# A change to a kernel

A Trainium2 kernel in Tile for eight cores. Each change is traced through the code before it is run; then its result is given, and at the end why.

## The inputs

From the reference program:

~~~python
kernel_name = 'mk_xattn_seq_d1_seqx_r2_a74199'
~~~

The reference program's inputs, by name, type and shape, before any split over the cores:

~~~text
x: bfloat16 [2, 2048, 640]
ctx_2048: bfloat16 [2, 77, 1024]
fside_Bx4x4_0: bfloat16 [2, 4, 4]
L0_xattn_w_q: bfloat16 [640, 640]
L0_xattn_w_k: bfloat16 [1024, 640]
L0_xattn_w_v: bfloat16 [1024, 640]
L0_xattn_w_k_ip: bfloat16 [1024, 640]
L0_xattn_w_v_ip: bfloat16 [1024, 640]
L0_xattn_w_out: bfloat16 [640, 640]
L0_xattn_b_out: bfloat16 [640]
~~~

## The kernel

This version passes the check below.

~~~python
import numpy as np
from concourse import mybir, bass
from concourse.libnrt import get_dma_mask_from_physical
import concourse.libnrt as libnrt
from concourse.kernels.custom_comms.mesh import tile_mesh_allgather_device
BF = mybir.dt.bfloat16
F32 = mybir.dt.float32
I32 = mybir.dt.int32
SAFE_LOG = 40.0
ALU = mybir.AluOpType
ACTF = mybir.ActivationFunctionType
AX = mybir.AxisListType.X
def input_shard_spec():
    heads = (None, ("core_b", "hbm"))
    return {
        "x": ("core_a", ("core_b", "hbm"), None),
        "ctx_2048": ("core_a", None, None),
        "fside_Bx4x4_0": ("core_a", None, None),
        "L0_xattn_w_k": heads,
        "L0_xattn_w_v": heads,
        "L0_xattn_w_k_ip": heads,
        "L0_xattn_w_v_ip": heads,
    }
def phys(logical, arm):
    return libnrt.logical_to_physical_core_id(logical, arm.pa.node_id, trn_type="TRN2")
def popcount(v):
    return bin(v).count("1")
def correction_weights():
    w = np.zeros((128, 5, 77), np.float32)
    for i in range(4):
        for g in range(5):
            w[32 * i + g, g, 0:69] = -1.0
            w[32 * i + 5 + g, g, 69:77] = -1.0
            for base, value in ((10, -9984.0), (15, -16.0)):
                for m in range(4):
                    w[32 * i + base + m, g, 73 + m] = value
                w[32 * i + base + 4, g, 69:73] = value
    return w
def kernel(tc, ins, outs):
    nc = tc.nc
    bf_np = mybir.dt.np(BF)
    x, out = ins["x"], outs[0]
    ctx, bbox = ins["ctx_2048"], ins["fside_Bx4x4_0"]
    wk, wv = ins["L0_xattn_w_k"], ins["L0_xattn_w_v"]
    wki, wvi = ins["L0_xattn_w_k_ip"], ins["L0_xattn_w_v_ip"]
    wq, wout, bout = ins["L0_xattn_w_q"], ins["L0_xattn_w_out"], ins["L0_xattn_b_out"]
    ov = out.rearrange("b (q s) d -> s (b q) d", q=4)
    POOL, SP = mybir.EngineType.Pool, mybir.EngineType.SP
    ident_d = nc.inline_tensor(np.eye(128, dtype=np.float32).astype(bf_np), name="ident_d")
    cw_d = nc.inline_tensor(correction_weights().astype(bf_np), name="cw_d")
    rows = np.arange(128)
    pos = np.zeros((4, 128, 8), np.float32)
    pos[:, :, 0] = ((rows % 64).astype(np.float32) / np.float32(63))[None]
    for q in range(4):
        for c in range(4):
            pos[q, :, 1 + c] = (8 * q + 2 * c + rows // 64).astype(np.float32) / np.float32(31)
    pos[:, 0:69, 5] = 1.0
    pos[:, 69:77, 6] = 1.0
    pos_d = nc.inline_tensor(pos, name="pos_d")
    PE, ACT, DVE = mybir.EngineType.PE, mybir.EngineType.Activation, mybir.EngineType.DVE
    units = [(0, 128), (128, 128), (256, 128), (384, 64), (448, 64)]
    NU = len(units)
    chunks = [(u, 0, 640) for u in range(NU - 1)] + [(NU - 1, 0, 320), (NU - 1, 320, 320)]
    NC = len(chunks)
    SEM_K, SEM_V, SEM_F = NC, NC + 1, NC + 2
    def groups(u):
        return ((0, 2), (2, 2), (4, 1)) if units[u][1] == 128 else ((0, 4), (4, 1))
    def rounds(u):
        return ((0, 4), (4, 1)) if units[u][1] == 128 else ((0, 5),)
    first_record = np.cumsum([0] + [len(groups(u)) for u in range(NU)])
    NR = int(first_record[-1])
    with tc.sbuf_pool(name="sb", bufs=1) as sb, tc.psum_pool(name="psS", bufs=1) as psS, \
            tc.psum_pool(name="psW", bufs=4) as psW, tc.sbuf_pool(name="wk", bufs=2) as work:
        xs = sb.tile([128, 3, 640], BF, name="xs")
        xl = sb.tile([64, 2, 640], BF, name="xl")
        chk = sb.tile([128, 2, NR], F32, name="chk")
        good = sb.tile([128, 2 * NR], BF, name="good")
        good1 = sb.tile([128, 2], BF, name="good1")
        flag = sb.tile([1, 16], I32, name="flag")
        flags = sb.tile([1, 8, 16], I32, name="flags")
        any_bad = sb.tile([1, 1], I32, name="any_bad")
        wqs = sb.tile([128, 5, 640], BF, name="wqs")
        wos = sb.tile([128, 5, 640], BF, name="wos")
        ctxs = sb.tile([77, 1024], BF, name="ctxs")
        wkv = sb.tile([128, 4, 8, 160], BF, name="wkv")
        ident = sb.tile([128, 128], BF, name="ident")
        cw = sb.tile([128, 5, 77], BF, name="cw")
        posn = sb.tile([128, 8], F32, name="posn")
        bb = sb.tile([128, 16], BF, name="bb")
        bb32 = sb.tile([128, 4, 4], F32, name="bb32")
        brow = sb.tile([128, 640], BF, name="brow")
        warm_in = sb.tile([128, 512], BF, name="warm_in")
        nc.vector.memset(warm_in[:], 0.0)
        nc.vector.memset(good1[:], 1.0)
        nc.vector.memset(flag[:], 0)
        nc.scalar.dma_start(out=ident[:], in_=ident_d[:, :])
        pid = nc.scalar.partition_id()
        nc.scalar.dma_start(out=bb[:], in_=bbox.rearrange("o m k -> o (m k)").broadcast_to([128, 16]))
        nc.scalar.dma_start(out=posn[:], in_=pos_d[bass.ds(pid % 4, 1), :, :].rearrange("o p c -> p (o c)"))
        nc.scalar.dma_start(out=cw[:], in_=cw_d[:, :, :])
        nc.scalar.preload_act_table_set("natural_log_exp_and_others")
        def load_context_weight(n, w):
            nc.sync.dma_start(out=wkv[:, n], in_=w.rearrange("(p j) n -> p j n", j=8))
        nc.sync.dma_start(out=ctxs[:], in_=ctx[0])
        nc.sync.dma_start(out=xs[:, 0], in_=x[0, 0:128])
        nc.sync.dma_start(out=wqs[:], in_=wq.rearrange("(k p) n -> p k n", p=128))
        load_context_weight(0, wki)
        load_context_weight(1, wk)
        nc.sync.dma_start(out=xs[:, 1:3], in_=x[0, 128:384].rearrange("(c p) d -> p c d", p=128))
        load_context_weight(2, wvi)
        load_context_weight(3, wv)
        nc.sync.dma_start(out=xl[:], in_=x[0, 384:512].rearrange("(c p) d -> p c d", p=64))
        def x_rows(u):
            return xs[:, u, :] if u < 3 else xl[:, u - 3, :]
        ctxT = sb.tile([128, 8, 77], BF, name="ctxT")
        ctxI = sb.tile([128, 8, 77], BF, name="ctxI")
        kown = sb.tile([77, 160], BF, name="kown")
        vown = sb.tile([77, 2, 160], BF, name="vown")
        ktown = sb.tile([32, 5, 77], BF, name="ktown")
        kT = sb.tile([128, 5, 77], BF, name="kT")
        vt = sb.tile([77, 640], BF, name="vt")
        vi = sb.tile([77, 640], BF, name="vi")
        xT = sb.tile([128, 5, 512], BF, name="xT")
        qT = sb.tile([128, 5, 512], BF, name="qT")
        inx = sb.tile([128, 2, 4], F32, name="inx")
        iny = sb.tile([128, 2, 4, 4], F32, name="iny")
        ins_ = sb.tile([128, 4, 4], F32, name="ins_")
        mk = sb.tile([128, 4, 5], F32, name="mk")
        cm = sb.tile([128, 4, 4, 32], BF, name="cm")
        corr = sb.tile([128, 512], BF, name="corr")
        cmask = sb.tile([128, 512], BF, name="cmask")
        xb = sb.tile([128, NU, 640], F32, name="xb")
        onest = sb.tile([77, 2, 32], BF, name="onest")
        oT = sb.tile([128, 5, 512], BF, name="oT")
        alls = [sb.tile([units[u][1], 8, n], BF, name=f"all{u}_{n0}") for u, n0, n in chunks]
        nc.gpsimd.memset(ctxI[:], 0.0)
        nc.gpsimd.memset(cm[:], 0.0)
        def copy(engine, o, i):
            (nc.scalar.copy if engine is ACT else nc.vector.tensor_copy)(o, i)
        def warm(n):
            o = psW.tile([128, 512], F32, name="warm_out", tag="w")
            for _ in range(n):
                nc.tensor.matmul(o[:], lhsT=warm_in[:, 0:128], rhs=warm_in[:], start=True, stop=True)
        def ctx_transposed():
            cv = ctxs[:].rearrange("t (p j) -> t j p", j=8)
            for j0 in (0, 4):
                tp = psW.tile([128, 4, 128], BF, name="tp", tag="w")
                for j in range(4):
                    nc.tensor.transpose(tp[:, j, 0:77], cv[:, j0 + j, :], ident[0:77, 0:77])
                copy(DVE, ctxT[:, j0:j0 + 4, :], tp[:, :, 0:77])
                copy(ACT, ctxI[:, j0:j0 + 4, 69:77], tp[:, :, 69:77])
        def project_context(s):
            o = psW.tile([128, 160], F32, name="kv", tag="w")
            for j in range(8):
                nc.tensor.matmul(o[0:77, :], lhsT=ctxI[:, j, :], rhs=wkv[:, s, j, :], start=j == 0, stop=False)
            for j in range(8):
                nc.tensor.matmul(o[0:69, :], lhsT=ctxT[:, j, 0:69], rhs=wkv[:, s + 1, j, :], start=False, stop=j == 7)
            return o
        def x_transposed(u, engine):
            r0, n = units[u]
            tp = psW.tile([128, 5, n], BF, name="tpx", tag="w")
            for k in range(5):
                nc.tensor.transpose(tp[:, k, :], x_rows(u)[:, 128 * k:128 * k + 128], ident[0:n, 0:n])
            copy(engine, xT[:, :, r0:r0 + n], tp[:])
        def masks():
            nc.vector.tensor_copy(bb32[:].rearrange("p m k -> p (m k)"), bb[:])
            nc.vector.tensor_scalar(out=inx[:, 0], in0=bb32[:, :, 0], scalar1=posn[:, 0:1], scalar2=None, op0=ALU.is_le)
            nc.vector.tensor_scalar(out=inx[:, 1], in0=bb32[:, :, 2], scalar1=posn[:, 0:1], scalar2=None, op0=ALU.is_ge)
            yv = posn[:, 1:5][:, :, None].broadcast_to([128, 4, 4])
            nc.vector.tensor_tensor(out=iny[:, 0], in0=bb32[:, None, :, 1].broadcast_to([128, 4, 4]), in1=yv, op=ALU.is_le)
            nc.vector.tensor_tensor(out=iny[:, 1], in0=bb32[:, None, :, 3].broadcast_to([128, 4, 4]), in1=yv, op=ALU.is_ge)
            nc.vector.tensor_tensor(out=inx[:, 0], in0=inx[:, 0], in1=inx[:, 1], op=ALU.mult)
            nc.vector.tensor_tensor(out=iny[:, 0], in0=iny[:, 0], in1=iny[:, 1], op=ALU.mult)
            nc.vector.tensor_copy(onest[:, 0, :], posn[0:77, 5:6].broadcast_to([77, 32]))
            nc.vector.tensor_tensor(out=ins_[:], in0=iny[:, 0], in1=inx[:, 0:1, :].broadcast_to([128, 4, 4]), op=ALU.mult)
            nc.vector.tensor_copy(onest[:, 1, :], posn[0:77, 6:7].broadcast_to([77, 32]))
            nc.vector.tensor_scalar(out=mk[:, :, 0:4], in0=ins_[:], scalar1=-1.0, scalar2=1.0, op0=ALU.mult, op1=ALU.add)
            nc.vector.tensor_reduce(out=mk[:, :, 4], in_=ins_[:], axis=AX, op=ALU.max)
            for lo in (10, 15):
                nc.vector.tensor_copy(cm[:, :, :, lo:lo + 5], mk[:][:, :, None, :].broadcast_to([128, 4, 4, 5]))
        def mask_transposed():
            tm = psW.tile([128, 4, 128], BF, name="tm", tag="w")
            for c in range(4):
                nc.tensor.transpose(tm[:, c, :], cm[:, c].rearrange("p i s -> p (i s)"), ident[:])
            nc.vector.tensor_copy(cmask[:], tm[:].rearrange("p c r -> p (c r)"))
        def queries(u):
            r0, n = units[u]
            cs = slice(r0, r0 + n)
            for g0, ng in rounds(u):
                qp = psW.tile([128, ng, n], F32, name="qp", tag="w")
                for g in range(ng):
                    for k in range(5):
                        nc.tensor.matmul(qp[:, g, :], lhsT=wqs[:, k, 128 * (g0 + g):128 * (g0 + g) + 128], rhs=xT[:, k, cs],
                                         start=k == 0, stop=k == 4)
                copy(DVE, qT[:, g0:g0 + ng, cs], qp[:])
        def row_scores(c):
            cs = slice(128 * c, 128 * c + 128)
            sm = [psS.tile([128, 2, 512], F32, name=f"sm{a}", tag=f"s{a}") for a in range(2)]
            for i in range(4):
                rs = slice(32 * i, 32 * i + 32)
                nc.tensor.matmul(sm[i // 2][:, i % 2, 0:385], lhsT=cmask[rs, cs], rhs=cw[rs].rearrange("p g t -> p (g t)"),
                                 start=True, stop=False, tile_position=(32 * i, 0))
            for g in range(5):
                for i in range(4):
                    rs = slice(32 * i, 32 * i + 32)
                    nc.tensor.matmul(sm[i // 2][:, i % 2, 77 * g:77 * g + 77], lhsT=qT[rs, g, cs], rhs=kT[rs, g, :],
                                     start=False, stop=g == 4, tile_position=(32 * i, 0))
            return sm
        def row_maxima(c, sm):
            for a in range(2):
                v = sm[a][:, :, 0:385].rearrange("p i (g t) -> p i g t", g=5)
                nc.vector.tensor_reduce(out=cm[:, c, 2 * a:2 * a + 2, 0:5], in_=v[:, :, :, 0:69], axis=AX, op=ALU.max)
                nc.vector.tensor_reduce(out=cm[:, c, 2 * a:2 * a + 2, 5:10], in_=v[:, :, :, 69:77], axis=AX, op=ALU.max)
        def corrections(c):
            cs = slice(128 * c, 128 * c + 128)
            t = psS.tile([128, 128], BF, name="t", tag="s0")
            nc.tensor.transpose(t[:], cm[:, c].rearrange("p i s -> p (i s)"), ident[:])
            nc.vector.tensor_copy(corr[:, cs], t[:])
        def key_scores(u, P, g0, ng, mask):
            r0, n = units[u]
            cs = slice(r0, r0 + n)
            st = [psS.tile([128, 2, 512], F32, name=f"st{a}", tag=f"s{a}") for a in range(2)]
            for g in range(g0, g0 + ng):
                for w, first in ((kT, True), (cw, False)):
                    for i in range(4):
                        rs = slice(32 * i, 32 * i + 32)
                        nc.tensor.matmul(st[i // 2][0:77, i % 2, n * (g - g0):n * (g - g0) + n], lhsT=w[rs, g, :],
                                         rhs=qT[rs, g, cs] if first else mask[rs, cs],
                                         start=first, stop=not first, tile_position=(32 * i, 0))
            for a in range(2):
                nc.scalar.activation(P[:, 2 * a:2 * a + 2, g0:g0 + ng, :],
                                     st[a][0:77, :, 0:n * ng].rearrange("p i (g r) -> p i g r", g=ng), ACTF.Exp)
        def weighted(u, P, g0, ng):
            n = units[u][1]
            kk = (69, 77)
            if 2 * ng * n == 512:
                d2 = psW.tile([128, 2, ng, n], F32, name="d2", tag="w")
                o2 = psW.tile([128, 2, ng, n], F32, name="o2", tag="w")
            else:
                do = psW.tile([128, 2, 2, ng, n], F32, name="do", tag="w")
                d2, o2 = do[:, 0], do[:, 1]
            for t in range(2):
                for i in range(4):
                    nc.tensor.matmul(d2[32 * i:32 * i + 32, t], lhsT=onest[0:kk[t], t, :], rhs=P[0:kk[t], i, g0:g0 + ng, :],
                                     start=True, stop=True, tile_position=(0, 32 * i))
            for t, v in ((0, vt), (1, vi)):
                for g in range(ng):
                    for i in range(4):
                        hd = 4 * (g0 + g) + i
                        nc.tensor.matmul(o2[32 * i:32 * i + 32, t, g, :], lhsT=v[0:kk[t], 32 * hd:32 * hd + 32],
                                         rhs=P[0:kk[t], i, g0 + g, :], start=True, stop=True, tile_position=(0, 32 * i))
            rd = work.tile([128, 2, ng, n], F32, name="rd", tag=f"rd{g0}")
            ld = work.tile([128, 2, ng, n], F32, name="ld", tag=f"ld{g0}")
            nc.scalar.activation(ld[:], d2[:, :, :, :], ACTF.Ln)
            nc.scalar.activation(rd[:], ld[:], ACTF.Exp, scale=-1.0)
            return u, g0, ng, o2, rd, ld
        def normalize(u, g0, ng, o2, rd, ld):
            r0, n = units[u]
            on = work.tile([128, 2, ng, n], BF, name="on", tag=f"on{g0}")
            nc.vector.tensor_tensor(out=on[:], in0=o2[:, :, :, :], in1=rd[:], op=ALU.mult)
            nc.vector.tensor_tensor(out=oT[:, g0:g0 + ng, r0:r0 + n], in0=on[:, 0], in1=on[:, 1], op=ALU.add)
        def record_range(u, g0, ng, o2, rd, ld):
            r = int(first_record[u]) + [g for g, _ in groups(u)].index(g0)
            nc.vector.tensor_reduce(out=chk[:, :, r], in_=ld[:].rearrange("p t g r -> p t (g r)"), axis=AX,
                                    op=ALU.max, apply_absolute_value=True)
        def out_matmuls(u):
            r0, n = units[u]
            ops = [psW.tile([128, 320], F32, name="op", tag="w") for _ in range(2)]
            for g in range(5):
                for h in range(2):
                    nc.tensor.matmul(ops[h][0:n, :], lhsT=oT[:, g, r0:r0 + n], rhs=wos[:, g, 320 * h:320 * h + 320],
                                     start=g == 0, stop=g == 4)
            return ops
        def add_residual(o, u, ops, h):
            n = units[u][1]
            nc.vector.tensor_tensor(out=o, in0=ops[h][0:n, :], in1=xb[0:n, u, 320 * h:320 * h + 320], op=ALU.add)
        def project_out(cc, u):
            ops = out_matmuls(u)
            last = u == NU - 1
            for h in range(2):
                k = u + h if last else u
                n0 = 320 * h - chunks[k][1]
                add_residual(alls[k][:, 0, n0:n0 + 320], u, ops, h)
                if last:
                    deliver(cc, k)
            if not last:
                deliver(cc, u)
        def deliver(cc, k):
            u, n0, cols = chunks[k]
            r0, n = units[u]
            a = alls[k]
            for arm in tc.SwitchCoreId(engines=[POOL, SP], n=256):
                r = arm.logical % 8
                base = arm.logical - r
                p0 = phys(base, arm)
                if r == 0:
                    tot = sum(popcount(get_dma_mask_from_physical(phys(base + s, arm), p0)) for s in range(1, 8))
                    cc.wait_inc(cc.sems[k], tot, acquire=[a[:]])
                    nc.sync.dma_start(out=ov[r0:r0 + n, :, n0:n0 + cols], in_=a[:])
                else:
                    cc.remote_dma(a[:, r, :], a[:, 0, :], remote_sem=cc.sems[k], pid=p0 % 8,
                                  routing_id=arm.pa.rid,
                                  dma_engine_mask=get_dma_mask_from_physical(phys(arm.logical, arm), p0))
        def exchange(cc, sem, parts):
            for arm in tc.SwitchCoreId(engines=[POOL], n=256):
                r = arm.logical % 8
                base, q = arm.logical - r, r % 4
                transfers = []
                for t in range(4):
                    p = phys(base + r - q + t, arm)
                    transfers.append(bass.RemoteDMATransfer(dma_engine_mask=0x000f << (4 * t), pieces=[
                        ([bass.Src(a)], [bass.Dst(b, rid=arm.pa.rid, pnc=p % 8, write_sem=cc.sems[sem].sem)])
                        for a, b in parts(q)]))
                cc.remote_dma_fused(transfers)
        def k_pieces(q):
            for j in range(5):
                g, i = divmod(5 * q + j, 4)
                yield ktown[:, j, :], kT[32 * i:32 * i + 32, g, :]
        def v_pieces(q):
            yield vown[:, 0, :], vt[:, 160 * q:160 * q + 160]
            yield vown[:, 1, :], vi[:, 160 * q:160 * q + 160]
        with tc.collective(replica_groups=[list(range(8))],
                           shared_outs=[kT[:], vt[:], vi[:], flags[:]] + [a[:] for a in alls], sems=NC + 3) as cc, \
                tc.manual_schedule(engines={PE, ACT, DVE, POOL}):
            warm(5)
            ctx_transposed()
            x_transposed(0, DVE)
            warm(4)
            queries(0)
            ko = project_context(0)
            nc.scalar.activation(kown[:], ko[0:77, :], ACTF.Copy, scale=float(32 ** -0.5))
            kt_ps = psW.tile([32, 5, 128], BF, name="kt_ps", tag="w")
            for g in range(5):
                nc.tensor.transpose(kt_ps[:, g, 0:77], kown[:, 32 * g:32 * g + 32], ident[0:77, 0:77])
            nc.scalar.copy(ktown[:], kt_ps[:, :, 0:77])
            exchange(cc, SEM_K, k_pieces)
            cc.wait_inc(cc.sems[SEM_K], 16, acquire=[kT[:]])
            x_transposed(1, ACT)
            masks()
            nc.vector.memset(wos[:, 0, 0:1], 0.0)
            nc.vector.memset(brow[:, 0:1], 0.0)
            nc.sync.dma_start(out=wos[:], in_=wout.rearrange("(g p) n -> p g n", p=128))
            nc.sync.dma_start(out=brow[:], in_=bout[None, :].broadcast_to([128, 640]))
            queries(1)
            mask_transposed()
            pending = []
            for u in range(NU):
                P = work.tile([77, 4, 5, units[u][1]], BF, name="P", tag="P")
                rs = rounds(u)
                key_scores(u, P, *rs[0], cmask)
                if u == 0:
                    vo = project_context(2)
                    for t in range(2):
                        nc.vector.tensor_scalar(out=vown[:, t, :], in0=vo[0:77, :], scalar1=posn[0:77, 5 + t:6 + t], scalar2=None, op0=ALU.mult)
                    exchange(cc, SEM_V, v_pieces)
                    cc.wait_inc(cc.sems[SEM_V], 16, acquire=[vt[:], vi[:]])
                    for w in range(NU):
                        n = units[w][1]
                        nc.gpsimd.tensor_tensor(out=xb[0:n, w, :], in0=x_rows(w), in1=brow[0:n, :], op=ALU.add)
                    for w in range(2, NU):
                        x_transposed(w, ACT)
                for p in pending:
                    normalize(*p)
                if u + 2 < NU:
                    queries(u + 2)
                elif u == NU - 2:
                    warm(4)
                if u:
                    project_out(cc, u - 1)
                    for p in pending:
                        record_range(*p)
                if len(rs) == 2:
                    key_scores(u, P, *rs[1], cmask)
                pending = [weighted(u, P, g0, ng) for g0, ng in groups(u)]
            warm(4)
            for p in pending:
                normalize(*p)
            project_out(cc, NU - 1)
            for p in pending:
                record_range(*p)
            nc.vector.tensor_scalar(out=good[:], in0=chk[:].rearrange("p t n -> p (t n)"), scalar1=SAFE_LOG, scalar2=None, op0=ALU.is_le)
            nc.vector.tensor_reduce(out=good1[:, 0:1], in_=good[:], axis=AX, op=ALU.min)
            count = psW.tile([1, 1], F32, name="count", tag="w")
            nc.tensor.matmul(count[:], lhsT=good1[:, 0:1], rhs=good1[:, 1:2], start=True, stop=True)
            nc.vector.tensor_scalar(out=flag[:, 0:1], in0=count[:], scalar1=128.0, scalar2=None, op0=ALU.not_equal)
            cc.remote_dma_broadcast_einops(flags[:], flag[:], remote_sem=cc.sems[SEM_F], repeat="R p f -> S p R f")
            cc.wait_inc(cc.sems[SEM_F], 16, acquire=[flags[:]])
            nc.vector.tensor_reduce(out=any_bad[:], in_=flags[:, :, 0], axis=AX, op=ALU.max)
        bad = nc.values_load(any_bad[:], min_val=0, max_val=1)
        with tc.If(bad != 0, preferred_fallthrough_block=False):
            for c in range(4):
                sm = row_scores(c)
                row_maxima(c, sm)
                corrections(c)
            for u in range(NU):
                r0, n = units[u]
                P = work.tile([77, 4, 5, n], BF, name="P", tag="P")
                for g0, ng in rounds(u):
                    key_scores(u, P, g0, ng, corr)
                for g0, ng in groups(u):
                    normalize(*weighted(u, P, g0, ng))
                ops = out_matmuls(u)
                mine = work.tile([n, 640], BF, name="mine", tag="mine")
                every = work.tile([n, 8, 640], BF, name="every", tag="every")
                for h in range(2):
                    add_residual(mine[:, 320 * h:320 * h + 320], u, ops, h)
                tile_mesh_allgather_device(tc, every[:], mine[:], "R p f -> S p R f", replica_groups=[list(range(8))])
                nc.sync.dma_start(out=ov[r0:r0 + n], in_=every[:])
~~~

## The check

Each version is built for the chip and then run in the instruction-level simulator with its race detector on. The run must end, and the outputs must be finite and agree with the reference within bounds. A version can fail by a data race, a semaphore race, a deadlock, NaN or inf, wrong values, a read of memory that it has not written, or a refusal by the build. The simulator fills memory that was never written with NaN and refuses most reads of bytes that still belong to an earlier tile. Tile gives a tile its slot at its first write; tiles of one tag take their slots in the order in which the code first writes them, while other ready work may be reordered; a deadlock over slots is found when the kernel is built.

## Change 1, to the kernel above

~~~diff
--- before.py
+++ after.py
@@ -58,7 +58,7 @@
     pos[:, 69:77, 6] = 1.0
     pos_d = nc.inline_tensor(pos, name="pos_d")
     PE, ACT, DVE = mybir.EngineType.PE, mybir.EngineType.Activation, mybir.EngineType.DVE
-    units = [(0, 128), (128, 128), (256, 128), (384, 64), (448, 64)]
+    units = [(0, 128), (128, 128), (256, 128), (384, 128)]
     NU = len(units)
     chunks = [(u, 0, 640) for u in range(NU - 1)] + [(NU - 1, 0, 320), (NU - 1, 320, 320)]
     NC = len(chunks)
@@ -67,13 +67,16 @@
         return ((0, 2), (2, 2), (4, 1)) if units[u][1] == 128 else ((0, 4), (4, 1))
     def rounds(u):
         return ((0, 4), (4, 1)) if units[u][1] == 128 else ((0, 5),)
-    first_record = np.cumsum([0] + [len(groups(u)) for u in range(NU)])
-    NR = int(first_record[-1])
+    NR = 2 + len(groups(NU - 1))
     with tc.sbuf_pool(name="sb", bufs=1) as sb, tc.psum_pool(name="psS", bufs=1) as psS, \
             tc.psum_pool(name="psW", bufs=4) as psW, tc.sbuf_pool(name="wk", bufs=2) as work:
         xs = sb.tile([128, 3, 640], BF, name="xs")
-        xl = sb.tile([64, 2, 640], BF, name="xl")
+        xl = sb.tile([units[3][1], NU - 3, 640], BF, name="xl")
         chk = sb.tile([128, 2, NR], F32, name="chk")
+        acc = sb.tile([128, 512], F32, name="acc")
+        acc4 = sb.tile([128, 2, 128], F32, name="acc4")
+        nc.gpsimd.memset(acc[:], 0.0)
+        nc.gpsimd.memset(acc4[:], 0.0)
         good = sb.tile([128, 2 * NR], BF, name="good")
         good1 = sb.tile([128, 2], BF, name="good1")
         flag = sb.tile([1, 16], I32, name="flag")
@@ -109,7 +112,7 @@
         nc.sync.dma_start(out=xs[:, 1:3], in_=x[0, 128:384].rearrange("(c p) d -> p c d", p=128))
         load_context_weight(2, wvi)
         load_context_weight(3, wv)
-        nc.sync.dma_start(out=xl[:], in_=x[0, 384:512].rearrange("(c p) d -> p c d", p=64))
+        nc.sync.dma_start(out=xl[:], in_=x[0, 384:512].rearrange("(c p) d -> p c d", p=units[3][1]))
         def x_rows(u):
             return xs[:, u, :] if u < 3 else xl[:, u - 3, :]
         ctxT = sb.tile([128, 8, 77], BF, name="ctxT")
@@ -259,10 +262,12 @@
             on = work.tile([128, 2, ng, n], BF, name="on", tag=f"on{g0}")
             nc.vector.tensor_tensor(out=on[:], in0=o2[:, :, :, :], in1=rd[:], op=ALU.mult)
             nc.vector.tensor_tensor(out=oT[:, g0:g0 + ng, r0:r0 + n], in0=on[:, 0], in1=on[:, 1], op=ALU.add)
-        def record_range(u, g0, ng, o2, rd, ld):
-            r = int(first_record[u]) + [g for g, _ in groups(u)].index(g0)
-            nc.vector.tensor_reduce(out=chk[:, :, r], in_=ld[:].rearrange("p t g r -> p t (g r)"), axis=AX,
-                                    op=ALU.max, apply_absolute_value=True)
+        def accumulate_range(u, g0, ng, o2, rd, ld):
+            a = acc[:, 0:ng * units[u][1] * 2] if g0 < 4 else acc4[:, :, 0:units[u][1]]
+            v = ld[:].rearrange("p t g r -> p (t g r)" if g0 < 4 else "p t g r -> p t (g r)")
+            nc.gpsimd.tensor_tensor(out=a, in0=v, in1=a, op=ALU.abs_max)
+        def record_range(r, v):
+            nc.vector.tensor_reduce(out=chk[:, :, r], in_=v, axis=AX, op=ALU.max, apply_absolute_value=True)
         def out_matmuls(u):
             r0, n = units[u]
             ops = [psW.tile([128, 320], F32, name="op", tag="w") for _ in range(2)]
@@ -337,12 +342,13 @@
             cc.wait_inc(cc.sems[SEM_K], 16, acquire=[kT[:]])
             x_transposed(1, ACT)
             masks()
+            x_transposed(2, DVE)
             nc.vector.memset(wos[:, 0, 0:1], 0.0)
             nc.vector.memset(brow[:, 0:1], 0.0)
             nc.sync.dma_start(out=wos[:], in_=wout.rearrange("(g p) n -> p g n", p=128))
             nc.sync.dma_start(out=brow[:], in_=bout[None, :].broadcast_to([128, 640]))
+            mask_transposed()
             queries(1)
-            mask_transposed()
             pending = []
             for u in range(NU):
                 P = work.tile([77, 4, 5, units[u][1]], BF, name="P", tag="P")
@@ -357,18 +363,18 @@
                     for w in range(NU):
                         n = units[w][1]
                         nc.gpsimd.tensor_tensor(out=xb[0:n, w, :], in0=x_rows(w), in1=brow[0:n, :], op=ALU.add)
-                    for w in range(2, NU):
-                        x_transposed(w, ACT)
+                    for w in range(3, NU):
+                        x_transposed(w, DVE)
                 for p in pending:
                     normalize(*p)
+                for p in pending:
+                    accumulate_range(*p)
                 if u + 2 < NU:
                     queries(u + 2)
                 elif u == NU - 2:
                     warm(4)
                 if u:
                     project_out(cc, u - 1)
-                    for p in pending:
-                        record_range(*p)
                 if len(rs) == 2:
                     key_scores(u, P, *rs[1], cmask)
                 pending = [weighted(u, P, g0, ng) for g0, ng in groups(u)]
@@ -376,8 +382,10 @@
             for p in pending:
                 normalize(*p)
             project_out(cc, NU - 1)
-            for p in pending:
-                record_range(*p)
+            for r, p in enumerate(pending):
+                record_range(r + 2, p[5][:].rearrange("p t g r -> p t (g r)"))
+            record_range(0, acc[:].rearrange("p (t r) -> p t r", t=2))
+            record_range(1, acc4[:])
             nc.vector.tensor_scalar(out=good[:], in0=chk[:].rearrange("p t n -> p (t n)"), scalar1=SAFE_LOG, scalar2=None, op0=ALU.is_le)
             nc.vector.tensor_reduce(out=good1[:, 0:1], in_=good[:], axis=AX, op=ALU.min)
             count = psW.tile([1, 1], F32, name="count", tag="w")
~~~

### Trace

1. Hunks in order.
   - `units` goes from five entries to four, the last being `(384, 128)`. This moves `NU`, `chunks`, `NC`, the semaphore numbers, `alls`, `xb` and every loop over units.
   - `first_record` goes, and `NR = 2 + len(groups(NU - 1))` resizes `chk` and `good`.
   - `xl` becomes `[128, 1, 640]`, and its load uses `p=128`.
   - `acc` and `acc4` are new SBUF tiles with gpsimd memsets.
   - `record_range` is split: `accumulate_range` on gpsimd reads `ld`, and `record_range(r, v)` on Vector writes `chk`.
   - `x_transposed(2, DVE)` moves up after `masks()`, and `mask_transposed()` now precedes `queries(1)`. Both use psW tag `w`.
   - The loop at u=0 transposes units from 3 on, copying on DVE. The range work moves from after `project_out` to after `normalize`.
   - The tail records the last pending groups, then `acc` and `acc4`.

2. Unit arithmetic. `NU` = 4. `chunks` = (0,0,640), (1,0,640), (2,0,640), (3,0,320), (3,320,320), so `NC` = 5. `SEM_K`, `SEM_V`, `SEM_F` are 5, 6, 7, and `sems=NC + 3` gives 8, indices 0 to 7. In `project_out` with u=3, `k = u + h` gives 3 and 4, and `n0 = 320 * h - chunks[k][1]` gives 0 both times, inside the `[128, 8, 320]` tiles. `deliver` writes `ov[384:512]` with columns 0 and 320. All 512 rows are covered once, and each chunk keeps its own semaphore.

3. The `xl` tile. `units[3][1]` = 128 and `NU - 3` = 1, so the rearrange of 128 rows with p=128 gives c=1, matching `[128, 1, 640]`. `x_rows(3)` is `xl[:, 0, :]`, 128 partitions. In `x_transposed(3)` the identity is `ident[0:128, 0:128]` and the output `xT[:, :, 384:512]`. Index 4 is never requested. Shapes agree.

4. Space. `alls` falls from 51200 to 40960 bytes per partition, `xb` by 2560, `xl` by 1280. `acc` and `acc4` add 2048 + 1024. Work tags keep their maxima, since 128-row units already set P, `mine` and `every`. SBUF shrinks. In PSUM, `tpx` is 1280 bytes, `qp` is 2048 at ng=4, and `do` is 2·2·128·4 = 2048; each fits one bank, four for psW and four for `s0`/`s1`.

5. Does unit 3 fit one bank per score group? `rounds(3)` is ((0,4),(4,1)); columns reach 128·3+128 = 512, exactly a bank of fp32. For each g, the `kT` matmul starts and the `cw` matmul ends that slice before the next g starts in the same bank and rows. The Trainium skill's PSUM page says a starting matmul clears written bits over the whole bank in the quadrants written; the earlier slice is already complete and its data remain. No sum is lost.

6. Could psW deadlock? `weighted` now always writes five tiles: d2, o2, d2, o2, do. Each d2 is read at once by the `Ln` activation, while both o2 and do live until `normalize`. While do is being written, the first d2 is released by an earlier activation, so at most four are held.
   - After u=0, three slots are held; at u=1 the first operation is `key_scores`, on psS, then `normalize` frees them before `queries(3)`.
   - After u=2 the same holds at u=3, with no query; `project_out` follows `normalize`.
   - The new case is the end: after u=3 there are three live tiles where the old n=64 unit left two, then `warm(4)` takes one tile before `normalize`. The second d2 has been released by ACT, so a fourth slot is free and the warm tile has no reader. With slots drawn from the free pool this closes.

   At u=2, `warm(4)` follows `normalize`.

7. The moved transposes. At `x_transposed(2, DVE)`, `xs[:, 1:3]` has its load earlier in the code and `ident` is loaded. PE writes tpx(1), tpx(2), tm, then two `qp`. Their copies are on ACT, DVE, DVE, DVE, DVE, each directly after its writer in code order. DVE runs `masks` first, which waits on `bb`, `posn` and the gpsimd memset of `cm`, none of which waits on these PE instructions. `queries(1)` needs xT columns 128 to 255 from `x_transposed(1)`; `queries(2)` at u=0 needs columns 256 to 383, now written earlier; `queries(3)` at u=1 needs columns 384 to 511, written at u=0. No column is read before its writer.

8. `mask_transposed()` reads `cm` after `masks` and writes `cmask`, first used by `key_scores` at u=0. Slots 0 to 9 of `cm` come from the gpsimd memset. Swapping it with `queries(1)` breaks no dependence.

9. `accumulate_range` shapes. For g0=0 and 2, ng=2: `acc[:, 0:2*128*2]` is `[128, 512]`, and `ld` `[128, 2, 2, 128]` flattens to 512 in order t, g, r. For g0=4, `acc4[:, :, 0:128]` meets `p t (g r)` = `[128, 2, 128]`. In the last record, `acc` viewed with t=2 gives `[128, 2, 256]`, where t is indeed the outermost index. The halves stay separate.

10. Is the operation legal on gpsimd? Both inputs and the output are fp32 in SBUF. `ld` comes from `work`, not PSUM, so the ban on gpsimd touching PSUM is met. The Trainium skill does not say whether `abs_max` is refused there; no printed line refuses it. This leaves a small build risk.

11. Are the accumulators written before reading, and ordered? `nc.gpsimd.memset(acc[:], 0.0)` covers all 512 columns, `acc4` likewise. The skill's GPSIMD page warns that consecutive Pool instructions are no barrier between cores when partitions cross; here each core reads its own partitions, and Tile also tracks these dependences. Updates at u=1 (three groups), u=2 and u=3 are in place at identical addresses.

12. `ld` slots. Each of ld0, ld2, ld4 has two buffers. u=0 takes the first and u=1 the second; u=2 needs u=0's, whose Pool reader was issued at u=1. u=3 needs u=1's, read at u=2. Every reader precedes the reuse in code order.

13. Pool neighbours. At u=1 the order is accumulate (three), then `deliver(cc, 0)`. The accumulations need only ACT results already in the code before; they wait on nothing from the delivery. The earlier Pool work, the V exchange and the `xb` adds, is unchanged apart from four trips. No cycle appears.

14. The check's columns. `enumerate(pending)` gives r+2 = 2, 3, 4 with `p[5]` = `ld`; records 0 and 1 fill the rest. `NR` = 5, so all ten columns of `chk` are written before `good` reads them. Units 0 to 2 are in the accumulators and unit 3 is direct, so every range is tested once. Since accumulated values are absolute, the second absolute maximum changes nothing.

15. The fallback loop uses n=128 for all four units, with `groups` and `rounds` already used by the first three. It normalizes each group immediately, so psW holds fewer tiles there.

16. Weighing. Shapes, semaphores, coverage and slots close. The riskiest new access is the gpsimd read-modify-write of `acc`, closed by its full memset and matching shapes; the remaining doubts are acceptance of `abs_max` on that engine and the free slot for the final warm tile. The forecast is a pass.

Verdict before the run: it passes the check (chance of passing: 82 in 100).

### Result

The version was refused by the build.

~~~text
AssertionError: tensor_tensor on nc.gpsimd: abs_max with in0 dt.float32, in1 dt.float32 and out dt.float32 has no Pool-engine datapath: with a floating-point out the Pool engine runs only pow, or add, subtract and mult on floating-point inputs (neuron-cc: NCC_IBIR766 "the Pool engine only supports pow/add/subtract/mult for float TensorTensor", or NCC_IXCG966 / NCC_IXCG083 when in0 is a 32- or 64-bit integer); use nc.vector.tensor_tensor
~~~

## Trying a fix

Step 10 raised `abs_max` only as a small risk and let it pass. The message refuses it: the instruction is `nc.gpsimd.tensor_tensor` in `accumulate_range`, whose `in0` is the `ld` view and whose `in1` and output are the `acc` or `acc4` view, all F32. With a floating-point output, the message gives Pool only pow, or add, subtract and mult on floating-point inputs, so SBUF placement and matching shapes cannot help. The change set this off with its line `op=ALU.abs_max` on gpsimd. The repair must put the same elementwise maximum on an engine that has it; `nc.vector`, which the message names, keeps the accumulators, the limit `SAFE_LOG` and every record. Sums on Pool would change what is tested. The other Pool `tensor_tensor`, for `xb`, is an add and is allowed.

~~~diff
--- before.py
+++ after.py
@@ -266,5 +266,5 @@
             a = acc[:, 0:ng * units[u][1] * 2] if g0 < 4 else acc4[:, :, 0:units[u][1]]
             v = ld[:].rearrange("p t g r -> p (t g r)" if g0 < 4 else "p t g r -> p t (g r)")
-            nc.gpsimd.tensor_tensor(out=a, in0=v, in1=a, op=ALU.abs_max)
+            nc.vector.tensor_tensor(out=a, in0=v, in1=a, op=ALU.abs_max)
         def record_range(r, v):
             nc.vector.tensor_reduce(out=chk[:, :, r], in_=v, axis=AX, op=ALU.max, apply_absolute_value=True)
~~~

The refused Pool instruction is gone, and its three groups per unit now follow `normalize` on Vector. `normalize` already waits for `rd`, which ACT makes after `ld`, so the move adds no cyclic wait; Tile orders the Pool memsets before the first update. No tile or byte is added. What remains is a fault that the early refusal hid, such as the free psW slot for the last `warm(4)`. A pass is likely. Chance of passing: 88 in 100.

The patched version stopped with an error in the simulator.

~~~text
concourse.bass_interp.WorkerFailure: Worker process crashed during simulation: 6 (exit code 1), 8 (exit code 1)
Worker 6 raised NotImplementedError: DVE TensorTensor out=[dt.float32@acc_109_set:[[512, 128], [1, 512]]] in=[dt.float32@ld_984_set:[[512, 128], [1, 512]], dt.float32@acc_109_set:[[512, 128], [1, 512]]] op=AluOpType.abs_max  update:S[DVE_88]++1 layer=timed_kernel: abs_max has no VectorE implementation on trn2 (neuron-cc rejects it); use GpSimd
(The other workers' errors are in this exception's `raised`, and on stderr.)
~~~

### A second try, on top of the first

The first try found the right instruction but its patch fell short: the Pool refusal is gone, and worker 6 now stops at the same update on Vector. The printed instruction reads `ld` and `acc` as float32, 128 partitions by 512, into `acc`, and trn2 has no VectorE `abs_max` for it. Its advice to use GpSimd meets the first message's refusal for a floating-point output, so neither engine takes this operation. Worker 8's own error is not printed, and is likely the same. The largest magnitude is the larger of the highest value and the negated lowest. The repair therefore keeps a running maximum and a running minimum, each starting from zero, and lets `record_range`, whose reduction takes absolute values, record both. The minimum needs two tiles and two more columns of `chk`; the direct records move up by two.

~~~diff
--- before.py
+++ after.py
@@ -68,5 +68,5 @@
     def rounds(u):
         return ((0, 4), (4, 1)) if units[u][1] == 128 else ((0, 5),)
-    NR = 2 + len(groups(NU - 1))
+    NR = 4 + len(groups(NU - 1))
     with tc.sbuf_pool(name="sb", bufs=1) as sb, tc.psum_pool(name="psS", bufs=1) as psS, \
             tc.psum_pool(name="psW", bufs=4) as psW, tc.sbuf_pool(name="wk", bufs=2) as work:
@@ -78,4 +78,8 @@
         nc.gpsimd.memset(acc[:], 0.0)
         nc.gpsimd.memset(acc4[:], 0.0)
+        low = sb.tile([128, 512], F32, name="low")
+        low4 = sb.tile([128, 2, 128], F32, name="low4")
+        nc.gpsimd.memset(low[:], 0.0)
+        nc.gpsimd.memset(low4[:], 0.0)
         good = sb.tile([128, 2 * NR], BF, name="good")
         good1 = sb.tile([128, 2], BF, name="good1")
@@ -264,7 +268,9 @@
             nc.vector.tensor_tensor(out=oT[:, g0:g0 + ng, r0:r0 + n], in0=on[:, 0], in1=on[:, 1], op=ALU.add)
         def accumulate_range(u, g0, ng, o2, rd, ld):
-            a = acc[:, 0:ng * units[u][1] * 2] if g0 < 4 else acc4[:, :, 0:units[u][1]]
+            n = units[u][1]
             v = ld[:].rearrange("p t g r -> p (t g r)" if g0 < 4 else "p t g r -> p t (g r)")
-            nc.vector.tensor_tensor(out=a, in0=v, in1=a, op=ALU.abs_max)
+            for wide, narrow, op in ((acc, acc4, ALU.max), (low, low4, ALU.min)):
+                a = wide[:, 0:ng * n * 2] if g0 < 4 else narrow[:, :, 0:n]
+                nc.vector.tensor_tensor(out=a, in0=v, in1=a, op=op)
         def record_range(r, v):
             nc.vector.tensor_reduce(out=chk[:, :, r], in_=v, axis=AX, op=ALU.max, apply_absolute_value=True)
@@ -384,7 +390,9 @@
             project_out(cc, NU - 1)
             for r, p in enumerate(pending):
-                record_range(r + 2, p[5][:].rearrange("p t g r -> p t (g r)"))
+                record_range(r + 4, p[5][:].rearrange("p t g r -> p t (g r)"))
             record_range(0, acc[:].rearrange("p (t r) -> p t r", t=2))
             record_range(1, acc4[:])
+            record_range(2, low[:].rearrange("p (t r) -> p t r", t=2))
+            record_range(3, low4[:])
             nc.vector.tensor_scalar(out=good[:], in0=chk[:].rearrange("p t n -> p (t n)"), scalar1=SAFE_LOG, scalar2=None, op0=ALU.is_le)
             nc.vector.tensor_reduce(out=good1[:, 0:1], in_=good[:], axis=AX, op=ALU.min)
~~~

Both updates use plain `max` and `min`, so the missing `abs_max` no longer matters, and either sign of a large `ld` still reaches `good`. `NR` is 7: records 0 to 3 are accumulators and 4 to 6 the last groups, so all 14 columns are written. The new tiles add 3072 bytes per partition, less than `alls` and `xb` gave back. The remaining risk is a hidden fault in the later delivery or flag exchange. Chance of passing: 88 in 100.

The patched version passed the check.

The patched version passed: a running maximum and minimum replace `abs_max`, which cures the fault; it was not run on a chip. It gives up the range update on Pool; Vector now runs two `tensor_tensor` per group. The first try took Vector for "an engine that has it", as the build's message advised; its run refuted that. "two more columns of `chk`" should be two more records, four columns, since `chk` is `[128, 2, NR]`.

## Why change 1 failed

Two rules decide the case, and both come from the messages. The Pool engine's `tensor_tensor` with a floating-point output has no `abs_max`, and the Vector engine on trn2 has none for a `tensor_tensor` either; the build caught the first, and the simulator the second.

Before the change these lines were safe because the absolute maximum was a reduction, `nc.vector.tensor_reduce(..., apply_absolute_value=True)`, and the one Pool `tensor_tensor`, for `xb`, used `ALU.add`.

The trace in hindsight. Step 10 went wrong. It asked whether `abs_max` is legal on gpsimd, checked dtype and memory space, and closed on "no printed line refuses it", which is the absence of a rule. The code showed that this was the only Pool `tensor_tensor` with an operation other than `ALU.add`, so the passing code gave no precedent for it. Nor did it give one on Vector, where the absolute value was taken inside a reduction. Step 16 named the doubt but still forecast a pass, which was false; it called the read-modify-write of `acc` the riskiest access, while the operation was what failed.

Step 6 counted correctly: a `weighted` pass over a 128-row unit writes five psW tiles and leaves two `o2` and one `do` held. Step 11's remark that each core reads its own partitions was not the deciding matter. The failing version was never built, so its own slots and order were not run. The patched version, with the same psW tiles, passed; its range updates run on Vector, so it does not test steps 12 and 13 for a Pool reader of `ld`.

To carry over. When a change moves elementwise work to another engine, check the operation itself for that engine, instruction and dtype. A Pool `tensor_tensor` with floating-point output is accepted by this build only for pow, or for add, subtract and mult on floating-point inputs; on trn2 a Vector `tensor_tensor` has no `abs_max` either, though a Vector `tensor_reduce` can take absolute values.
